# DLRM tower: last-block gather, transpose and store hand-offs, start-up table loads, and the order and size of the weight-split work

A Trainium2 kernel in raw Bass, reviewed for correctness before it was run.

## The reference

~~~python
import numpy as np
import jax
import jax.numpy as jnp
def _softmax(x, axis=-1):
    return jax.nn.softmax(x, axis=axis)
def _gelu(x):
    return jax.nn.gelu(x, approximate=True)
def _silu(x):
    return jax.nn.silu(x)
def _sigmoid(x):
    return jax.nn.sigmoid(x)
def _layernorm(x, axis=-1, eps=1e-05):
    m = jnp.mean(x, axis=axis, keepdims=True)
    v = jnp.var(x, axis=axis, keepdims=True)
    return (x - m) / jnp.sqrt(v + eps)
def _scatter_add(tgt, idx, src, axis=0):
    return tgt.at[idx].add(src)
def _segment_sum(src, seg, n):
    return jax.ops.segment_sum(src, seg, n)
kernel_name = 'mk_dlrm_tower_d1_rec_r8_887ed9'
def setup_inputs(seed: int=0):
    np.random.seed(seed)
    _w = jnp.asarray
    def _rec_inputs():
        import jax
        import jax.numpy as jnp
        _tk = jax.random.key(seed)
        ids = jnp.stack([jax.random.randint(jax.random.fold_in(_tk, 200 + f), (2048,), 0, v, jnp.int32) for f, v in enumerate([1250, 125000, 12500, 1000, 12500, 12500, 12500, 1000, 1250, 1000, 1000, 1000, 12500, 1000, 1250, 1000, 12500, 1000, 12500, 12500, 1250, 1000, 1000, 12500, 1000, 1000])], axis=1)
        tbl_0 = 0.05 * jax.random.normal(jax.random.fold_in(_tk, 500 + 0), (1250, 128), jnp.float32)
        tbl_1 = 0.05 * jax.random.normal(jax.random.fold_in(_tk, 500 + 1), (125000, 128), jnp.float32)
        tbl_2 = 0.05 * jax.random.normal(jax.random.fold_in(_tk, 500 + 2), (12500, 128), jnp.float32)
        tbl_3 = 0.05 * jax.random.normal(jax.random.fold_in(_tk, 500 + 3), (1000, 128), jnp.float32)
        tbl_4 = 0.05 * jax.random.normal(jax.random.fold_in(_tk, 500 + 4), (12500, 128), jnp.float32)
        tbl_5 = 0.05 * jax.random.normal(jax.random.fold_in(_tk, 500 + 5), (12500, 128), jnp.float32)
        tbl_6 = 0.05 * jax.random.normal(jax.random.fold_in(_tk, 500 + 6), (12500, 128), jnp.float32)
        tbl_7 = 0.05 * jax.random.normal(jax.random.fold_in(_tk, 500 + 7), (1000, 128), jnp.float32)
        tbl_8 = 0.05 * jax.random.normal(jax.random.fold_in(_tk, 500 + 8), (1250, 128), jnp.float32)
        tbl_9 = 0.05 * jax.random.normal(jax.random.fold_in(_tk, 500 + 9), (1000, 128), jnp.float32)
        tbl_10 = 0.05 * jax.random.normal(jax.random.fold_in(_tk, 500 + 10), (1000, 128), jnp.float32)
        tbl_11 = 0.05 * jax.random.normal(jax.random.fold_in(_tk, 500 + 11), (1000, 128), jnp.float32)
        tbl_12 = 0.05 * jax.random.normal(jax.random.fold_in(_tk, 500 + 12), (12500, 128), jnp.float32)
        tbl_13 = 0.05 * jax.random.normal(jax.random.fold_in(_tk, 500 + 13), (1000, 128), jnp.float32)
        tbl_14 = 0.05 * jax.random.normal(jax.random.fold_in(_tk, 500 + 14), (1250, 128), jnp.float32)
        tbl_15 = 0.05 * jax.random.normal(jax.random.fold_in(_tk, 500 + 15), (1000, 128), jnp.float32)
        tbl_16 = 0.05 * jax.random.normal(jax.random.fold_in(_tk, 500 + 16), (12500, 128), jnp.float32)
        tbl_17 = 0.05 * jax.random.normal(jax.random.fold_in(_tk, 500 + 17), (1000, 128), jnp.float32)
        tbl_18 = 0.05 * jax.random.normal(jax.random.fold_in(_tk, 500 + 18), (12500, 128), jnp.float32)
        tbl_19 = 0.05 * jax.random.normal(jax.random.fold_in(_tk, 500 + 19), (12500, 128), jnp.float32)
        tbl_20 = 0.05 * jax.random.normal(jax.random.fold_in(_tk, 500 + 20), (1250, 128), jnp.float32)
        tbl_21 = 0.05 * jax.random.normal(jax.random.fold_in(_tk, 500 + 21), (1000, 128), jnp.float32)
        tbl_22 = 0.05 * jax.random.normal(jax.random.fold_in(_tk, 500 + 22), (1000, 128), jnp.float32)
        tbl_23 = 0.05 * jax.random.normal(jax.random.fold_in(_tk, 500 + 23), (12500, 128), jnp.float32)
        tbl_24 = 0.05 * jax.random.normal(jax.random.fold_in(_tk, 500 + 24), (1000, 128), jnp.float32)
        tbl_25 = 0.05 * jax.random.normal(jax.random.fold_in(_tk, 500 + 25), (1000, 128), jnp.float32)
        _rk = jax.random.fold_in(_tk, 7)
        r_dense_features = -0.000520686 + 1.00062 * jax.random.normal(jax.random.fold_in(_rk, 101), (2048, 128), jnp.float32)
        W_top1 = 0.0405887 * jax.random.normal(jax.random.fold_in(_tk, 801), (607, 512), jnp.float32)
        W_top2 = 0.0441942 * jax.random.normal(jax.random.fold_in(_tk, 802), (512, 256), jnp.float32)
        W_top3 = 0.0625 * jax.random.normal(jax.random.fold_in(_tk, 803), (256, 1), jnp.float32)
        b_top1 = jnp.zeros((512,), jnp.float32)
        b_top2 = jnp.zeros((256,), jnp.float32)
        return (r_dense_features, ids, tbl_0, tbl_1, tbl_2, tbl_3, tbl_4, tbl_5, tbl_6, tbl_7, tbl_8, tbl_9, tbl_10, tbl_11, tbl_12, tbl_13, tbl_14, tbl_15, tbl_16, tbl_17, tbl_18, tbl_19, tbl_20, tbl_21, tbl_22, tbl_23, tbl_24, tbl_25, W_top1, b_top1, W_top2, b_top2, W_top3)
    r_dense_features, ids, tbl_0, tbl_1, tbl_2, tbl_3, tbl_4, tbl_5, tbl_6, tbl_7, tbl_8, tbl_9, tbl_10, tbl_11, tbl_12, tbl_13, tbl_14, tbl_15, tbl_16, tbl_17, tbl_18, tbl_19, tbl_20, tbl_21, tbl_22, tbl_23, tbl_24, tbl_25, W_top1, b_top1, W_top2, b_top2, W_top3 = _rec_inputs()
    def _L0_rec_setup():
        import jax, jax.numpy as jnp
        import numpy as np
        NUM_SPARSE = 26
        EMBED_DIM = 128
        BATCH = 2048
        key = jax.random.key(seed)
        k1, k2 = jax.random.split(key)
        dense_features = jax.random.normal(k1, (BATCH, EMBED_DIM), dtype=jnp.float32)
        sparse_features = jax.random.normal(k2, (BATCH, NUM_SPARSE, EMBED_DIM), dtype=jnp.float32)
        return {'dense_features': dense_features, 'sparse_features': sparse_features}
    _L0_rec_all = _L0_rec_setup()
    _L0_rec_in = {k: v for k, v in _L0_rec_all.items() if k in ()}
    del _L0_rec_all
    return {'r_dense_features': r_dense_features, 'ids': ids, 'tbl_0': tbl_0, 'tbl_1': tbl_1, 'tbl_2': tbl_2, 'tbl_3': tbl_3, 'tbl_4': tbl_4, 'tbl_5': tbl_5, 'tbl_6': tbl_6, 'tbl_7': tbl_7, 'tbl_8': tbl_8, 'tbl_9': tbl_9, 'tbl_10': tbl_10, 'tbl_11': tbl_11, 'tbl_12': tbl_12, 'tbl_13': tbl_13, 'tbl_14': tbl_14, 'tbl_15': tbl_15, 'tbl_16': tbl_16, 'tbl_17': tbl_17, 'tbl_18': tbl_18, 'tbl_19': tbl_19, 'tbl_20': tbl_20, 'tbl_21': tbl_21, 'tbl_22': tbl_22, 'tbl_23': tbl_23, 'tbl_24': tbl_24, 'tbl_25': tbl_25, 'W_top1': W_top1, 'b_top1': b_top1, 'W_top2': W_top2, 'b_top2': b_top2, 'W_top3': W_top3}
def reference(r_dense_features, ids, tbl_0, tbl_1, tbl_2, tbl_3, tbl_4, tbl_5, tbl_6, tbl_7, tbl_8, tbl_9, tbl_10, tbl_11, tbl_12, tbl_13, tbl_14, tbl_15, tbl_16, tbl_17, tbl_18, tbl_19, tbl_20, tbl_21, tbl_22, tbl_23, tbl_24, tbl_25, W_top1, b_top1, W_top2, b_top2, W_top3):
    import jax
    import jax.numpy as jnp
    def _L0_rec_ref(dense_features, sparse_features):
        import jax, jax.numpy as jnp
        import numpy as np
        NUM_SPARSE = 26
        EMBED_DIM = 128
        BATCH = 2048
        F = NUM_SPARSE + 1
        combined = jnp.concatenate([dense_features[:, None, :], sparse_features], axis=1)
        interactions = jnp.einsum('bfd,bgd->bfg', combined, combined)
        iu, ju = jnp.triu_indices(F, k=1)
        interactions_flat = interactions[:, iu, ju]
        return jnp.concatenate([dense_features, interactions_flat], axis=1)
    e = jnp.stack([tbl_0[ids[:, 0]], tbl_1[ids[:, 1]], tbl_2[ids[:, 2]], tbl_3[ids[:, 3]], tbl_4[ids[:, 4]], tbl_5[ids[:, 5]], tbl_6[ids[:, 6]], tbl_7[ids[:, 7]], tbl_8[ids[:, 8]], tbl_9[ids[:, 9]], tbl_10[ids[:, 10]], tbl_11[ids[:, 11]], tbl_12[ids[:, 12]], tbl_13[ids[:, 13]], tbl_14[ids[:, 14]], tbl_15[ids[:, 15]], tbl_16[ids[:, 16]], tbl_17[ids[:, 17]], tbl_18[ids[:, 18]], tbl_19[ids[:, 19]], tbl_20[ids[:, 20]], tbl_21[ids[:, 21]], tbl_22[ids[:, 22]], tbl_23[ids[:, 23]], tbl_24[ids[:, 24]], tbl_25[ids[:, 25]]], axis=1)
    z = _L0_rec_ref(r_dense_features, e)
    z = z.reshape(z.shape[0], -1)
    h = jnp.concatenate([z, r_dense_features], axis=1)
    h = jnp.maximum(h @ W_top1 + b_top1, 0.0)
    h = jnp.maximum(h @ W_top2 + b_top2, 0.0)
    y = h @ W_top3
    return y
_drawn_inputs = setup_inputs
def setup_inputs(seed=0):
    import zlib
    import numpy as np
    out = dict(_drawn_inputs(seed))
    spreads = {'b_top1': (0.0, 0.1), 'b_top2': (0.0, 0.1)}
    factors = {}
    for name, (base, spread) in spreads.items():
        noise = np.random.default_rng([zlib.crc32(name.encode()), seed]).standard_normal(out[name].shape)
        drawn = base * np.exp(spread * noise) if base else spread * noise
        out[name] = jnp.asarray(drawn.astype(out[name].dtype))
    for name, factor in factors.items():
        out[name] = (out[name] * factor).astype(out[name].dtype)
    return out
~~~

## The kernel before

This version passed the check below.

~~~python
from contextlib import ExitStack
import concourse.bass as bass
import numpy as np
from concourse import mybir
BATCH, FIELDS, DIM = 2048, 26, 128
FEATURES = FIELDS + 1
SMALL_ROWS = 1000
ONEHOT = [3, 7, 9, 10, 11, 13, 15, 17, 21, 22]
GATHER = [f for f in range(FIELDS) if f not in ONEHOT]
SLOTS = [0] + [1 + f for f in GATHER] + [1 + f for f in ONEHOT]
HALF = 128
BLOCK = 2 * HALF
BLOCKS = BATCH // BLOCK
HALVES = 2 * BLOCKS
SHIFTS = FEATURES // 2
PAIR_F = 9
PAIR_CHUNKS = FEATURES // PAIR_F
PAIR_ROWS = PAIR_F * SHIFTS
N1, N2 = 512, 256
QUAD, QROWS = 4, 32
GROUP_COLS = 64
PCOLS = 2 * FEATURES
TB = 2 * QROWS
def build_tower(nc, dense_t, dense_e, gather_ids, onehot_ids, tables, small_tables, row_numbers,
                identity, w1_pairs, w1_dense, b1, w2, b2, w3, out):
    f32, f32r, i32 = mybir.dt.float32, mybir.dt.float32r, mybir.dt.int32
    ALU, ACT = mybir.AluOpType, mybir.ActivationFunctionType
    NG, NO = len(GATHER), len(ONEHOT)
    GROUP = 4
    GROUPS = [(s, min(GROUP, NG - s)) for s in range(0, NG, GROUP)]
    NGR = len(GROUPS)
    TCHUNKS = 8
    TPART = SMALL_ROWS // TCHUNKS
    UNITS = [range(k, min(k + 2, NO)) for k in range(0, NO, 2)]
    NU = len(UNITS)
    SLOTS_OH = 3
    PART = TCHUNKS // 2
    IDS = 6
    BANK_ROWS = 8
    FILLS = QROWS // BANK_ROWS
    WRAP = FEATURES + SHIFTS
    EW = HALF * FEATURES
    BANDS = [(f, f + PAIR_F) for f in range(0, FEATURES, PAIR_F)]
    WRAPPED = len(BANDS)
    XCHUNKS = PAIR_CHUNKS + 1
    X_ORDER = (PAIR_CHUNKS, *range(PAIR_CHUNKS))
    K1, K2 = N1 // 128, N2 // 128
    LAST = BLOCKS - 1
    scratch = nc.dram_tensor("interaction_scratch", (FEATURES, WRAP, QUAD, TB), f32,
                             kind="Internal").ap()
    ctx = ExitStack()
    with ctx:
        def sb(name, shape, dt=f32):
            return ctx.enter_context(nc.sbuf_tensor(name, shape, dt))
        def sem(name):
            return ctx.enter_context(nc.semaphore(name))
        ident = sb("ident", [128, 128])
        rownum = sb("rownum", [TPART, TCHUNKS])
        idx = sb("idx", [128, HALVES * NG], i32)
        oh_ids = sb("oh_ids", [128, IDS, BLOCK], i32)
        rows = [sb(f"rows{e}", [128, NG, DIM]) for e in range(2)]
        emb = [sb(f"emb{e}", [128, EW]) for e in range(2)]
        tbl = [sb(f"tbl_{p}", [TPART, NO, TCHUNKS, DIM], f32r) for p in ("hi", "lo")]
        onehot = [sb(f"onehot{s}", [TPART, TCHUNKS, BLOCK], f32r) for s in range(SLOTS_OH)]
        dense = sb("dense", [128, BLOCK])
        inter = sb("inter", [128, PCOLS, TB])
        x = sb("x", [128, XCHUNKS, BLOCK])
        xr = [sb(f"x_{p}", [128, XCHUNKS, BLOCK], f32r) for p in ("hi", "lo")]
        w1r = [sb(f"w1_{p}", [128, XCHUNKS, N1], f32r) for p in ("hi", "lo")]
        w2r = [sb(f"w2_{p}", [128, K1, N2], f32r) for p in ("hi", "lo")]
        w3s = sb("w3s", [128, K2])
        b1s = sb("b1s", [128, K1])
        b2s = sb("b2s", [128, K2])
        h = sb("h", [128, 4, BLOCK])
        h1 = h[:, 0:2, :]
        h2 = h[:, 2:4, :]
        h1r = [sb(f"h1_{p}", [128, K1, BLOCK], f32r) for p in ("hi", "lo")]
        yrow = sb("yrow", [1, BLOCK])
        stage = [t[:, :, :].rearrange("p c b -> p (c b)") for t in (x, h)]
        flat = inter[:, :, :].rearrange("p g t -> p (g t)")
        stage += [flat[:, 1024 * s:1024 * (s + 1)] for s in range(2)]
        def pb(name):
            return ctx.enter_context(nc.psum_tensor(name, [128, 512], f32))
        ps_t = [pb(f"ps_t{b}") for b in range(2)]
        ps_o = [pb(f"ps_o{b}") for b in range(2)]
        ps_g = [pb(f"ps_g{b}") for b in range(2)]
        ps_m = [pb(f"ps_m{b}") for b in range(2)]
        last_l1 = [p[:, 0:BLOCK] for p in (*ps_o, *ps_t)]
        last_l2 = [p[:, 0:BLOCK] for p in ps_g]
        rownum_loaded = sem("rownum_loaded")
        ident_loaded = sem("ident_loaded")
        w3_biases_loaded = sem("w3_biases_loaded")
        stage_loaded = [sem(f"stage_loaded{s}") for s in range(len(stage))]
        idx_loaded = [sem(f"idx_loaded{s}") for s in range(2)]
        ids_loaded = [sem(f"ids_loaded{s}") for s in range(IDS)]
        dense_loaded = sem("dense_loaded")
        gathered = [[sem(f"gathered{e}_{g}") for g in range(NGR)] for e in range(2)]
        stage_hi = sem("stage_hi")
        stage_split = sem("stage_split")
        w1_dense_added = sem("w1_dense_added")
        onehot_ready = sem("onehot_ready")
        onehot_used = sem("onehot_used")
        onehot_placed = sem("onehot_placed")
        dense_placed = sem("dense_placed")
        transposed = sem("transposed")
        rows_placed = sem("rows_placed")
        gram_done = sem("gram_done")
        gram_copied = sem("gram_copied")
        inter_stored = [sem(f"inter_stored{b}") for b in range(WRAPPED + 1)]
        last_stored = [sem(f"last_stored{b}") for b in range(WRAPPED + 1)]
        x_loaded = [sem(f"x_loaded{c}") for c in range(XCHUNKS)]
        x_hi = sem("x_hi")
        x_split = sem("x_split")
        l1_done = sem("l1_done")
        h1_ready = sem("h1_ready")
        h1_split = sem("h1_split")
        l2_done = sem("l2_done")
        h2_ready = sem("h2_ready")
        l3_done = sem("l3_done")
        y_copied = sem("y_copied")
        y_stored = sem("y_stored")
        def wait(eng, s, value):
            if value > 0:
                eng.wait_ge(s, value)
        items = [(small_tables[k].rearrange("(p c) d -> p (c d)", c=TCHUNKS), TPART, TCHUNKS * DIM)
                 for k in range(NO)]
        items += [(w1_pairs[:, 0:2, :].rearrange("p c n -> p (c n)"), PAIR_ROWS, 2 * N1),
                  (w1_pairs[:, 2, :], PAIR_ROWS, N1),
                  (w1_dense.rearrange("p c n -> p (c n)"), 128, 2 * N1),
                  (w2.rearrange("p c n -> p (c n)"), 128, K1 * N2)]
        ITEMS = len(items)
        DENSE_ITEM = NO + 2
        def slot_of(n):
            return n % 4 if n < NO else (n - NO) % 2
        def users(n):
            return [m for m in range(n + 1) if slot_of(m) == slot_of(n)]
        def split_of(n):
            if n < NO:
                parts = [t[:, n, :, :].rearrange("p c d -> p (c d)") for t in tbl]
            elif n == NO:
                parts = [t[0:PAIR_ROWS, 0:2, :].rearrange("p c n -> p (c n)") for t in w1r]
            elif n == NO + 1:
                parts = [t[0:PAIR_ROWS, 2, :] for t in w1r]
            elif n == DENSE_ITEM:
                parts = [t[:, PAIR_CHUNKS, :] for t in w1r]
            else:
                parts = [t[:, :, :].rearrange("p c n -> p (c n)") for t in w2r]
            return (N1 if n in (NO + 1, DENSE_ITEM) else 1024, *parts)
        block = ctx.enter_context(nc.Block())
        def store_band(eng, i, b, quads, stored):
            f0, f1 = BANDS[b]
            g1 = min(f1 + SHIFTS, FEATURES)
            eng.wait_ge(gram_copied, 2 * FILLS * (i + 1))
            for q in quads:
                c, s = divmod(q, 2)
                p, col = GROUP_COLS * c + FEATURES * s, FEATURES * s
                eng.dma_start(scratch[f0:f1, f0 + 1:g1, q, :],
                              inter[p + f0:p + f1, col + f0 + 1:col + g1, :]).then_inc(stored[b], 16)
        def store_wrapped(eng, i, quads, stored):
            f0 = SHIFTS + 1
            eng.wait_ge(gram_copied, 2 * FILLS * (i + 1))
            for q in quads:
                c, s = divmod(q, 2)
                p, col = GROUP_COLS * c + FEATURES * s, FEATURES * s
                eng.dma_start(scratch[f0:FEATURES, FEATURES:WRAP, q, :],
                              inter[p + f0:p + FEATURES, col:col + SHIFTS, :]).then_inc(stored[WRAPPED], 16)
        def load_stage(eng, n):
            src, r, w = items[n]
            if len(users(n)) > 1:
                eng.wait_ge(stage_split, users(n)[-2] + 1)
            for p0, p1 in ((0, 112), (112, r)):
                eng.dma_start(stage[slot_of(n)][p0:p1, 0:w], src[p0:p1, :]
                             ).then_inc(stage_loaded[slot_of(n)], 16)
        def load_x(eng, i, c):
            for b in (c, WRAPPED) if c > 0 else (c,):
                if i == LAST and b >= 2:
                    eng.wait_ge(last_stored[b], 16 * QUAD)
                else:
                    eng.wait_ge(inter_stored[b], 16 * QUAD * (i + 1))
            src = bass.AP(tensor=scratch.tensor, offset=(PAIR_F * c * (WRAP + 1) + 1) * BLOCK,
                          ap=[[BLOCK, SHIFTS], [(WRAP + 1) * BLOCK, PAIR_F], [1, BLOCK]])
            eng.dma_start(x[0:PAIR_ROWS, c, :], src).then_inc(x_loaded[c], 16)
        @block.sync
        def _(sp):
            def load_ids(n):
                wait(sp, onehot_ready, 2 * (n - IDS + 1))
                i, k = divmod(n, NO)
                src = onehot_ids[i][:, BLOCK * k:BLOCK * (k + 1)]
                sp.dma_start(oh_ids[:, n % IDS, :], src.to_broadcast([128, BLOCK])
                             ).then_inc(ids_loaded[n % IDS], 16)
            def load_dense(i):
                wait(sp, dense_placed, 2 * i)
                sp.dma_start(dense[:, :], dense_e[i]).then_inc(dense_loaded, 16)
            def load_x_dense(i):
                wait(sp, x_split, XCHUNKS * i)
                if i == 0:
                    sp.wait_ge(stage_split, DENSE_ITEM + 1)
                sp.dma_start(x[:, PAIR_CHUNKS, :], dense_t[i]).then_inc(x_loaded[PAIR_CHUNKS], 16)
            def turn_interactions(i):
                load_x_dense(i)
                for b in range(len(BANDS)):
                    store_band(sp, i, b, range(QUAD), inter_stored)
                store_wrapped(sp, i, range(QUAD), inter_stored)
                load_ids(NO * (i + 1) + NO - 1)
                for c in range(PAIR_CHUNKS):
                    load_x(sp, i, c)
            def store_y(m):
                sp.wait_ge(y_copied, m + 1)
                sp.dma_start(out[m:m + 1, :], yrow[:, :]).then_inc(y_stored, 16)
            def load_idx(s, c0, c1):
                sp.dma_start(idx[:, c0:c1], gather_ids[:, c0:c1]).then_inc(idx_loaded[s], 16)
            sp.dma_start(rownum[:, :], row_numbers).then_inc(rownum_loaded, 16)
            load_idx(0, 0, 2 * NG)
            load_ids(0)
            load_ids(1)
            load_stage(sp, 2)
            load_ids(2)
            sp.dma_start(ident[:, :], identity).then_inc(ident_loaded, 16)
            load_stage(sp, 3)
            load_ids(3)
            load_dense(0)
            load_ids(4)
            load_ids(5)
            load_stage(sp, 4)
            load_ids(6)
            load_idx(1, 2 * NG, HALVES * NG)
            for n in range(5, NO):
                load_stage(sp, n)
                load_ids(n + 2)
            load_dense(1)
            for n in range(NO, ITEMS):
                load_stage(sp, n)
                load_ids(n + 2)
            for dst, src in ((w3s, w3), (b1s, b1), (b2s, b2)):
                sp.dma_start(dst[:, :], src).then_inc(w3_biases_loaded, 16)
            for n in range(ITEMS + 2, 2 * NO - 1):
                load_ids(n)
            for i in range(1, BLOCKS):
                turn_interactions(i - 1)
                if i < LAST:
                    load_dense(i + 1)
                    for n in range(NO * (i + 1), NO * (i + 2) - 1):
                        load_ids(n)
                if i >= 2:
                    store_y(i - 2)
            load_x_dense(LAST)
            store_band(sp, LAST, 0, range(0, 2), inter_stored)
            store_band(sp, LAST, 1, range(QUAD), inter_stored)
            for c in range(1, PAIR_CHUNKS):
                load_x(sp, LAST, c)
            store_y(LAST - 1)
            store_y(LAST)
            sp.wait_ge(y_stored, 16 * BLOCKS)
        @block.gpsimd
        def _(pool):
            for hh in range(HALVES):
                e = hh % 2
                if e == 0 and hh < 4:
                    pool.wait_ge(idx_loaded[hh // 2], 16)
                for g, (s, n) in enumerate(GROUPS):
                    wait(pool, transposed, NGR * (hh - 2) + g + 1)
                    for k in range(s, s + n):
                        pool.indirect_dma_start(
                            rows[e][:, k, :], None, tables[k],
                            bass.IndirectOffsetOnAxis(ap=idx[:, NG * hh + k:NG * hh + k + 1], axis=0),
                        ).then_inc(gathered[e][g], 16)
            store_wrapped(pool, LAST, range(QUAD), last_stored)
            store_band(pool, LAST, 2, range(QUAD), last_stored)
        @block.tensor
        def _(pe):
            def lookup(i, k):
                n, u = NO * i + k, NU * i + k // 2
                if i == 0:
                    pe.wait_ge(stage_split, k + 1)
                if k % 2 == 0:
                    wait(pe, onehot_placed, 2 * (u - 1))
                o = ps_o[u % 2][:, BLOCK * (k % 2):BLOCK * (k % 2 + 1)]
                for c in range(TCHUNKS):
                    if c % PART == 0:
                        pe.wait_ge(onehot_ready, 2 * n + c // PART + 1)
                    for p in range(2):
                        mm = pe.matmul(o, tbl[p][:, k, c, :], onehot[n % SLOTS_OH][:, c, :],
                                       start=(c + p == 0), stop=(c == TCHUNKS - 1 and p == 1))
                    if c % PART == PART - 1:
                        mm.then_inc(onehot_used, 1)
            def transposes(hh, g):
                e, (s, n) = hh % 2, GROUPS[g]
                q = NGR * hh + g
                pe.wait_ge(gathered[e][g], 16 * n * (hh // 2 + 1))
                wait(pe, rows_placed, q - 1)
                for k in range(n):
                    mm = pe.transpose(ps_t[q % 2][:, 128 * k:128 * (k + 1)], rows[e][:, s + k, :],
                                      ident[:, :])
                mm.then_inc(transposed, 1)
            def grams(hh):
                i, e = divmod(hh, 2)
                pe.wait_ge(rows_placed, NGR * (hh + 1))
                pe.wait_ge(onehot_placed, 2 * NU * (i + 1))
                pe.wait_ge(dense_placed, hh + 1)
                for b in range(FILLS):
                    n = FILLS * hh + b
                    wait(pe, gram_copied, n - 1)
                    for u in range(BANK_ROWS):
                        for c in range(2):
                            a = (2 * QROWS * c + 2 * (BANK_ROWS * b + u)) * FEATURES
                            mm = pe.matmul(ps_g[n % 2][GROUP_COLS * c:GROUP_COLS * c + PCOLS, PCOLS * u:PCOLS * (u + 1)],
                                           emb[e][:, a:a + PCOLS], emb[e][:, a:a + PCOLS],
                                           start=True, stop=True, tile_position=(0, GROUP_COLS * c))
                    mm.then_inc(gram_done, 1)
            def split_products(o, w, v, chunks, n, m=None):
                terms = [(c, a, b) for c in chunks for a, b in ((0, 0), (0, 1), (1, 0))]
                for t, (c, a, b) in enumerate(terms):
                    if m is not None and (a, b) == (0, 0):
                        pe.wait_ge(x_split, XCHUNKS * m + X_ORDER.index(c) + 1)
                    r = PAIR_ROWS if w is w1r and c < PAIR_CHUNKS else 128
                    mm = pe.matmul(o, w[a][0:r, c, 128 * n:128 * (n + 1)], v[b][0:r, c, :],
                                   start=(t == 0), stop=(t == len(terms) - 1))
                return mm
            def layer1(m, n):
                if n == 0:
                    wait(pe, h2_ready, K2 * m)
                    pe.wait_ge(stage_split, DENSE_ITEM + 1)
                if n == 1:
                    wait(pe, y_copied, m)
                if n >= 2:
                    pe.wait_ge(h1_ready, 2 * (K1 * m + n - 1))
                o = ps_m[n % 2][:, BLOCK * (n // 2):BLOCK * (n // 2 + 1)]
                split_products(o, w1r, xr, X_ORDER, n, m if n == 0 else None).then_inc(l1_done, 1)
            def layer2(m, n):
                if n == 0:
                    pe.wait_ge(stage_split, ITEMS)
                    pe.wait_ge(h1_split, K1 * (m + 1))
                o = ps_m[0][:, BLOCK * n:BLOCK * (n + 1)]
                split_products(o, w2r, h1r, range(K1), n).then_inc(l2_done, 1)
            def layer3(m):
                if m == 0:
                    pe.wait_ge(w3_biases_loaded, 16 * 3)
                if m == LAST:
                    pe.wait_ge(y_copied, m)
                for c in range(K2):
                    pe.wait_ge(h2_ready, K2 * m + c + 1)
                    mm = pe.matmul(ps_m[1][0:1, 0:BLOCK], w3s[:, c:c + 1], h2[:, c, :],
                                   start=(c == 0), stop=(c == K2 - 1))
                mm.then_inc(l3_done, 1)
            def last_layer1(chunks):
                for c in chunks:
                    k = X_ORDER.index(c)
                    if k == 0:
                        pe.wait_ge(rows_placed, NGR * HALVES)
                        pe.wait_ge(onehot_placed, 2 * NU * BLOCKS)
                    r = PAIR_ROWS if c < PAIR_CHUNKS else 128
                    pe.wait_ge(x_hi, XCHUNKS * LAST + k + 1)
                    for n in range(K1):
                        for a in range(2):
                            pe.matmul(last_l1[n], w1r[a][0:r, c, 128 * n:128 * (n + 1)], xr[0][0:r, c, :],
                                      start=(k + a == 0), stop=False)
                    pe.wait_ge(x_split, XCHUNKS * LAST + k + 1)
                    for n in range(K1):
                        mm = pe.matmul(last_l1[n], w1r[0][0:r, c, 128 * n:128 * (n + 1)], xr[1][0:r, c, :],
                                       start=False, stop=(k == XCHUNKS - 1))
                        if k == XCHUNKS - 1:
                            mm.then_inc(l1_done, 1)
            def last_layer2():
                pe.wait_ge(gram_copied, FILLS * HALVES)
                for c in range(K1):
                    pe.wait_ge(h1_ready, 2 * (K1 * LAST + c + 1))
                    for n in range(K2):
                        for a in range(2):
                            pe.matmul(last_l2[n], w2r[a][:, c, 128 * n:128 * (n + 1)], h1r[0][:, c, :],
                                      start=(c + a == 0), stop=False)
                    pe.wait_ge(h1_split, K1 * LAST + c + 1)
                    for n in range(K2):
                        mm = pe.matmul(last_l2[n], w2r[0][:, c, 128 * n:128 * (n + 1)], h1r[1][:, c, :],
                                       start=False, stop=(c == K1 - 1))
                        if c == K1 - 1:
                            mm.then_inc(l2_done, 1)
            def first_body():
                lookup(0, 0)
                lookup(0, 1)
                pe.wait_ge(ident_loaded, 16)
                transposes(0, 0)
                lookup(0, 2)
                lookup(0, 3)
                transposes(0, 1)
                lookup(0, 4)
                lookup(0, 5)
                transposes(0, 2)
                lookup(0, 6)
                transposes(0, 3)
                lookup(0, 7)
                transposes(1, 0)
                lookup(0, 8)
                transposes(1, 1)
                lookup(0, 9)
                transposes(1, 2)
                transposes(1, 3)
                grams(0)
                grams(1)
            def lookups(i):
                for u in range(NU):
                    lookup(i, 2 * u)
                    lookup(i, 2 * u + 1)
                    if u < NGR:
                        transposes(2 * i, u)
            def body(i):
                a, b, m = 2 * i, 2 * i + 1, i - 1
                lookups(i)
                layer1(m, 0)
                layer1(m, 1)
                transposes(b, 0)
                layer1(m, 2)
                layer1(m, 3)
                transposes(b, 1)
                grams(a)
                transposes(b, 2)
                layer2(m, 0)
                transposes(b, 3)
                layer2(m, 1)
                grams(b)
                layer3(m)
            def last_body():
                a, b, m = 2 * LAST, 2 * LAST + 1, LAST - 1
                lookups(LAST)
                layer1(m, 0)
                layer1(m, 1)
                transposes(b, 0)
                layer1(m, 2)
                layer1(m, 3)
                transposes(b, 1)
                grams(a)
                transposes(b, 2)
                layer2(m, 0)
                transposes(b, 3)
                grams(b)
                layer2(m, 1)
                layer3(m)
            first_body()
            for i in range(1, LAST):
                body(i)
            last_body()
            pe.wait_ge(inter_stored[0], 16 * QUAD * BLOCKS)
            last_layer1([PAIR_CHUNKS])
            last_layer1(range(PAIR_CHUNKS))
            last_layer2()
            layer3(LAST)
        @block.scalar
        def _(act):
            def split_hi(n):
                w, hi, lo = split_of(n)
                s = slot_of(n)
                act.wait_ge(stage_loaded[s], 32 * len(users(n)))
                if n == DENSE_ITEM:
                    act.wait_ge(w1_dense_added, 1)
                nc.scalar.activation(hi, stage[s][0:items[n][1], 0:w], ACT.Copy).then_inc(stage_hi, 1)
            def emb_view(e):
                return emb[e][:, :].rearrange("d (r f) -> d r f", f=FEATURES)
            def place_onehot(i, u):
                n = len(UNITS[u])
                act.wait_ge(onehot_used, 2 * (NO * i + 2 * u + n))
                f = 1 + NG + 2 * u
                for e in range(2):
                    if u == 0:
                        wait(act, gram_done, FILLS * (2 * i - 1 + e))
                    src = ps_o[(NU * i + u) % 2][:, 0:BLOCK * n].rearrange(
                        "d (k e r) -> d e k r", k=n, e=2)[:, e, :, :]
                    dst = emb_view(e)[:, :, f:f + n].rearrange("d r k -> d k r")
                    nc.scalar.activation(dst, src, ACT.Copy).then_inc(onehot_placed, 1)
            def place_dense(i):
                act.wait_ge(dense_loaded, 16 * (i + 1))
                for e in range(2):
                    wait(act, gram_done, FILLS * (2 * i - 1 + e))
                    nc.scalar.activation(emb_view(e)[:, :, 0], dense[:, HALF * e:HALF * (e + 1)], ACT.Copy
                                         ).then_inc(dense_placed, 1)
            def place_rows(hh, g):
                if g == 0:
                    wait(act, gram_done, FILLS * (hh - 1))
                s, n = GROUPS[g]
                q = NGR * hh + g
                act.wait_ge(transposed, q + 1)
                src = ps_t[q % 2][:, 0:128 * n].rearrange("d (k r) -> d r k", r=128)
                nc.scalar.activation(emb_view(hh % 2)[:, :, 1 + s:1 + s + n], src, ACT.Copy
                                     ).then_inc(rows_placed, 1)
            def copy_grams(hh):
                i, e = divmod(hh, 2)
                if e == 0:
                    for stored in inter_stored:
                        wait(act, stored, 16 * QUAD * i)
                    if i == 0:
                        act.wait_ge(stage_split, NO)
                for b in range(FILLS):
                    n = FILLS * hh + b
                    act.wait_ge(gram_done, n + 1)
                    src = ps_g[n % 2][:, 0:BANK_ROWS * PCOLS].rearrange("p (t g) -> p g t", g=PCOLS)
                    t = QROWS * e + BANK_ROWS * b
                    nc.scalar.activation(inter[:, :, t:t + BANK_ROWS], src, ACT.Copy).then_inc(gram_copied, 1)
            def split_x_hi(m, chunks):
                for c in chunks:
                    r = 128 if c == PAIR_CHUNKS else PAIR_ROWS
                    act.wait_ge(x_loaded[c], 16 * (m + 1))
                    if c == PAIR_CHUNKS:
                        wait(act, l1_done, K1 * m)
                    nc.scalar.activation(xr[0][0:r, c, :], x[0:r, c, :], ACT.Copy).then_inc(x_hi, 1)
            def relu1(m, n, src):
                wait(act, h1_split, K1 * m + n - 1)
                if n == 0:
                    wait(act, l2_done, K2 * m)
                if m + n == 0:
                    act.wait_ge(stage_split, ITEMS)
                    act.wait_ge(w3_biases_loaded, 16 * 3)
                nc.scalar.activation(h1[:, n % 2, :], src, ACT.Relu, bias=b1s[:, n:n + 1]
                                     ).then_inc(h1_ready, 1)
                nc.scalar.activation(h1r[0][:, n, :], src, ACT.Relu, bias=b1s[:, n:n + 1]
                                     ).then_inc(h1_ready, 1)
            def relus1(m, pair):
                for n in pair:
                    act.wait_ge(l1_done, K1 * m + n + 1)
                    relu1(m, n, ps_m[n % 2][:, BLOCK * (n // 2):BLOCK * (n // 2 + 1)])
            def relus2(m):
                wait(act, l3_done, m)
                act.wait_ge(l2_done, K2 * (m + 1))
                for n in range(K2):
                    nc.scalar.activation(h2[:, n, :], ps_m[0][:, BLOCK * n:BLOCK * (n + 1)],
                                         ACT.Relu, bias=b2s[:, n:n + 1]).then_inc(h2_ready, 1)
            def copy_y(m):
                act.wait_ge(l3_done, m + 1)
                wait(act, y_stored, 16 * m)
                nc.scalar.activation(yrow[:, :], ps_m[1][0:1, 0:BLOCK], ACT.Copy).then_inc(y_copied, 1)
            def first_body():
                act.wait_ge(idx_loaded[0], 16)
                load_stage(act, 0)
                load_stage(act, 1)
                for k in range(4):
                    split_hi(k)
                place_onehot(0, 0)
                place_rows(0, 0)
                place_dense(0)
                split_hi(4)
                split_hi(5)
                place_onehot(0, 1)
                place_rows(0, 1)
                split_hi(6)
                split_hi(7)
                place_onehot(0, 2)
                place_rows(0, 2)
                split_hi(8)
                split_hi(9)
                place_rows(0, 3)
                place_onehot(0, 3)
                place_rows(1, 0)
                place_rows(1, 1)
                place_onehot(0, 4)
                place_rows(1, 2)
                place_rows(1, 3)
                split_hi(NO)
                copy_grams(0)
                split_hi(NO + 1)
                split_hi(DENSE_ITEM)
                copy_grams(1)
                split_hi(DENSE_ITEM + 1)
            def place_lookups(i):
                for u in range(NU):
                    place_onehot(i, u)
                    if u < NGR:
                        place_rows(2 * i, u)
                    if u == 0:
                        place_dense(i)
                        if i > 1:
                            copy_y(i - 2)
                    if u == NGR - 1:
                        split_x_hi(i - 1, X_ORDER)
            def body(i):
                a, b, m = 2 * i, 2 * i + 1, i - 1
                place_lookups(i)
                relus1(m, (0, 1))
                place_rows(b, 0)
                relus1(m, (2, 3))
                place_rows(b, 1)
                copy_grams(a)
                place_rows(b, 2)
                place_rows(b, 3)
                relus2(m)
                copy_grams(b)
            def last_body():
                a, b, m = 2 * LAST, 2 * LAST + 1, LAST - 1
                place_lookups(LAST)
                relus1(m, (0, 1))
                place_rows(b, 0)
                relus1(m, (2, 3))
                place_rows(b, 1)
                split_x_hi(LAST, X_ORDER[:1])
                copy_grams(a)
                place_rows(b, 2)
                place_rows(b, 3)
                copy_grams(b)
                store_band(act, LAST, 0, range(2, QUAD), inter_stored)
                relus2(m)
                copy_y(m)
                load_x(act, LAST, 0)
            def last_relus():
                split_x_hi(LAST, X_ORDER[1:])
                for n in range(K1):
                    act.wait_ge(l1_done, K1 * LAST + n + 1)
                    relu1(LAST, n, last_l1[n])
                act.wait_ge(l3_done, LAST)
                for n in range(K2):
                    act.wait_ge(l2_done, K2 * LAST + n + 1)
                    nc.scalar.activation(h2[:, n, :], last_l2[n], ACT.Relu, bias=b2s[:, n:n + 1]
                                         ).then_inc(h2_ready, 1)
            first_body()
            for i in range(1, LAST):
                body(i)
            last_body()
            last_relus()
            copy_y(LAST)
        @block.vector
        def _(dve):
            def split_lo(n):
                r = items[n][1]
                w, hi, lo = split_of(n)
                s = stage[slot_of(n)]
                dve.wait_ge(stage_hi, n + 1)
                nc.vector.tensor_tensor(lo, s[0:r, 0:w], hi.bitcast(f32), ALU.subtract
                                        ).then_inc(stage_split, 1)
            def add_dense_weights():
                s = stage[slot_of(DENSE_ITEM)]
                dve.wait_ge(stage_loaded[slot_of(DENSE_ITEM)], 32 * len(users(DENSE_ITEM)))
                nc.vector.tensor_tensor(s[:, 0:N1], s[:, 0:N1], s[:, N1:2 * N1], ALU.add
                                        ).then_inc(w1_dense_added, 1)
            def make_onehot(n):
                dve.wait_ge(ids_loaded[n % IDS], 16 * (n // IDS + 1))
                for c in range(TCHUNKS):
                    if c % PART == 0:
                        wait(dve, onehot_used, 2 * (n - SLOTS_OH) + c // PART + 1)
                    op = nc.vector.tensor_scalar(onehot[n % SLOTS_OH][:, c, :], oh_ids[0:TPART, n % IDS, :],
                                                 rownum[:, c:c + 1], None, ALU.is_equal)
                    if c % PART == PART - 1:
                        op.then_inc(onehot_ready, 1)
            def split_x_lo(m, places):
                for k in places:
                    c = X_ORDER[k]
                    r = 128 if c == PAIR_CHUNKS else PAIR_ROWS
                    dve.wait_ge(x_hi, XCHUNKS * m + k + 1)
                    nc.vector.tensor_tensor(xr[1][0:r, c, :], x[0:r, c, :],
                                            xr[0][0:r, c, :].bitcast(f32), ALU.subtract
                                            ).then_inc(x_split, 1)
            def split_h1_lo(m, chunks):
                for n in chunks:
                    dve.wait_ge(h1_ready, 2 * (K1 * m + n + 1))
                    nc.vector.tensor_tensor(h1r[1][:, n, :], h1[:, n % 2, :],
                                            h1r[0][:, n, :].bitcast(f32), ALU.subtract
                                            ).then_inc(h1_split, 1)
            for b in range(2):
                nc.vector.memset(ps_g[b][:, :], 0.0)
            dve.wait_ge(rownum_loaded, 16)
            make_onehot(0)
            for k in range(NO):
                if k + 1 < NO:
                    make_onehot(k + 1)
                split_lo(k)
            make_onehot(NO)
            split_lo(NO)
            make_onehot(NO + 1)
            split_lo(NO + 1)
            add_dense_weights()
            make_onehot(NO + 2)
            split_lo(DENSE_ITEM)
            for i in range(1, BLOCKS):
                n = NO * i
                make_onehot(n + 3)
                if i == 1:
                    split_lo(DENSE_ITEM + 1)
                make_onehot(n + 4)
                for k in range(5, NO):
                    make_onehot(n + k)
                split_x_lo(i - 1, range(XCHUNKS))
                if i < LAST:
                    make_onehot(n + NO)
                split_h1_lo(i - 1, (0, 1))
                split_h1_lo(i - 1, (2, 3))
                if i < LAST:
                    make_onehot(n + NO + 1)
                    make_onehot(n + NO + 2)
            split_x_lo(LAST, range(XCHUNKS))
            split_h1_lo(LAST, range(K1))
def kernel(**inputs):
    import concourse.bacc as bacc
    from concourse.bass_utils import run_bass_kernel_spmd
    a = {k: np.asarray(v) for k, v in inputs.items()}
    order = np.arange(BLOCK).reshape(2, 2, 2, QROWS).transpose(2, 0, 3, 1).reshape(-1)
    ids = a["ids"].reshape(BLOCKS, BLOCK, FIELDS)[:, order, :]
    gather_ids = ids[..., GATHER].reshape(BLOCKS, 2, HALF, len(GATHER)).transpose(2, 0, 1, 3).reshape(
        HALF, HALVES * len(GATHER))
    onehot_ids = ids[..., ONEHOT].transpose(0, 2, 1)
    dense_t = a["r_dense_features"].reshape(BLOCKS, BLOCK, DIM).transpose(0, 2, 1)
    w1 = a["W_top1"]
    row_of, n = {}, DIM
    for f in range(FEATURES):
        for g in range(f + 1, FEATURES):
            row_of[f, g] = n
            n += 1
    pairs = [row_of[tuple(sorted((SLOTS[f], SLOTS[(f + k) % FEATURES])))]
             for c in range(PAIR_CHUNKS) for k in range(1, SHIFTS + 1)
             for f in range(PAIR_F * c, PAIR_F * (c + 1))]
    w1_pairs = w1[pairs].reshape(PAIR_CHUNKS, PAIR_ROWS, N1).transpose(1, 0, 2)
    w1_dense = np.stack([w1[:DIM], w1[n:]], axis=1)
    named = {
        "dense_t": dense_t,
        "dense_e": dense_t[:, :, order],
        "gather_ids": gather_ids,
        "onehot_ids": onehot_ids.reshape(BLOCKS, 1, len(ONEHOT) * BLOCK),
        "tables": [a[f"tbl_{f}"] for f in GATHER],
        "small_tables": [a[f"tbl_{f}"] for f in ONEHOT],
        "row_numbers": np.arange(SMALL_ROWS, dtype=np.float32).reshape(SMALL_ROWS // 8, 8),
        "identity": np.eye(128, dtype=np.float32),
        "w1_pairs": w1_pairs,
        "w1_dense": w1_dense,
        "b1": a["b_top1"].reshape(N1 // 128, 128).T,
        "w2": a["W_top2"].reshape(N1 // 128, 128, N2).transpose(1, 0, 2),
        "b2": a["b_top2"].reshape(N2 // 128, 128).T,
        "w3": a["W_top3"].reshape(N2 // 128, 128).T,
    }
    nc = bacc.Bacc("TRN2", target_bir_lowering=False, num_devices=1, dynamic_dma_scratch_size=4096)
    arrays = {}
    def declare(name, array):
        array = np.ascontiguousarray(array)
        arrays[name] = array
        return nc.dram_tensor(name, array.shape, mybir.dt.from_np(array.dtype), kind="ExternalInput").ap()
    args = {}
    for name, v in named.items():
        args[name] = ([declare(f"{name}_{n}", t) for n, t in enumerate(v)] if isinstance(v, list)
                      else declare(name, v))
    args["out"] = nc.dram_tensor("out", (BLOCKS, BLOCK), mybir.dt.float32, kind="ExternalOutput").ap()
    build_tower(nc, **args)
    result = run_bass_kernel_spmd(nc, [arrays], core_ids=[0])
    return result.results[0]["out"].reshape(BATCH, 1)
~~~

## The change

The change shortens both ends of a pipelined embedding-interaction-MLP kernel. At the tail, the last gathered field gets its own semaphore and a spare PSUM bank. Its three group mates can then be transposed early, and the wrapped-pair stores move from the GpSimd queue to the ScalarE queue. At the start, SyncE issues all table loads, in the order they are used. The VectorE weight splits are cut into 256-column pieces, and one-hot builds and Gram copies are moved ahead of weight preparation.

~~~diff
--- before.py
+++ after.py
@@ -103,12 +103,14 @@
         onehot_placed = sem("onehot_placed")
         dense_placed = sem("dense_placed")
         transposed = sem("transposed")
         rows_placed = sem("rows_placed")
+        last_gathered = sem("last_gathered")
+        last_transposed = sem("last_transposed")
         gram_done = sem("gram_done")
         gram_copied = sem("gram_copied")
         inter_stored = [sem(f"inter_stored{b}") for b in range(WRAPPED + 1)]
-        last_stored = [sem(f"last_stored{b}") for b in range(WRAPPED + 1)]
+        last_stored = sem("last_stored")
         x_loaded = [sem(f"x_loaded{c}") for c in range(XCHUNKS)]
         x_hi = sem("x_hi")
         x_split = sem("x_split")
         l1_done = sem("l1_done")
@@ -154,17 +156,17 @@
             for q in quads:
                 c, s = divmod(q, 2)
                 p, col = GROUP_COLS * c + FEATURES * s, FEATURES * s
                 eng.dma_start(scratch[f0:f1, f0 + 1:g1, q, :],
-                              inter[p + f0:p + f1, col + f0 + 1:col + g1, :]).then_inc(stored[b], 16)
-        def store_wrapped(eng, i, quads, stored):
+                              inter[p + f0:p + f1, col + f0 + 1:col + g1, :]).then_inc(stored, 16)
+        def store_wrapped(eng, i, quads):
             f0 = SHIFTS + 1
             eng.wait_ge(gram_copied, 2 * FILLS * (i + 1))
             for q in quads:
                 c, s = divmod(q, 2)
                 p, col = GROUP_COLS * c + FEATURES * s, FEATURES * s
                 eng.dma_start(scratch[f0:FEATURES, FEATURES:WRAP, q, :],
-                              inter[p + f0:p + FEATURES, col:col + SHIFTS, :]).then_inc(stored[WRAPPED], 16)
+                              inter[p + f0:p + FEATURES, col:col + SHIFTS, :]).then_inc(inter_stored[WRAPPED], 16)
         def load_stage(eng, n):
             src, r, w = items[n]
             if len(users(n)) > 1:
                 eng.wait_ge(stage_split, users(n)[-2] + 1)
@@ -172,10 +174,10 @@
                 eng.dma_start(stage[slot_of(n)][p0:p1, 0:w], src[p0:p1, :]
                              ).then_inc(stage_loaded[slot_of(n)], 16)
         def load_x(eng, i, c):
             for b in (c, WRAPPED) if c > 0 else (c,):
-                if i == LAST and b >= 2:
-                    eng.wait_ge(last_stored[b], 16 * QUAD)
+                if (i, b) == (LAST, 2):
+                    eng.wait_ge(last_stored, 16 * QUAD)
                 else:
                     eng.wait_ge(inter_stored[b], 16 * QUAD * (i + 1))
             src = bass.AP(tensor=scratch.tensor, offset=(PAIR_F * c * (WRAP + 1) + 1) * BLOCK,
                           ap=[[BLOCK, SHIFTS], [(WRAP + 1) * BLOCK, PAIR_F], [1, BLOCK]])
@@ -198,10 +200,10 @@
                 sp.dma_start(x[:, PAIR_CHUNKS, :], dense_t[i]).then_inc(x_loaded[PAIR_CHUNKS], 16)
             def turn_interactions(i):
                 load_x_dense(i)
                 for b in range(len(BANDS)):
-                    store_band(sp, i, b, range(QUAD), inter_stored)
-                store_wrapped(sp, i, range(QUAD), inter_stored)
+                    store_band(sp, i, b, range(QUAD), inter_stored[b])
+                store_wrapped(sp, i, range(QUAD))
                 load_ids(NO * (i + 1) + NO - 1)
                 for c in range(PAIR_CHUNKS):
                     load_x(sp, i, c)
             def store_y(m):
@@ -211,12 +213,14 @@
                 sp.dma_start(idx[:, c0:c1], gather_ids[:, c0:c1]).then_inc(idx_loaded[s], 16)
             sp.dma_start(rownum[:, :], row_numbers).then_inc(rownum_loaded, 16)
             load_idx(0, 0, 2 * NG)
             load_ids(0)
+            load_stage(sp, 0)
             load_ids(1)
-            load_stage(sp, 2)
+            load_stage(sp, 1)
             load_ids(2)
             sp.dma_start(ident[:, :], identity).then_inc(ident_loaded, 16)
+            load_stage(sp, 2)
             load_stage(sp, 3)
             load_ids(3)
             load_dense(0)
             load_ids(4)
@@ -243,10 +247,10 @@
                         load_ids(n)
                 if i >= 2:
                     store_y(i - 2)
             load_x_dense(LAST)
-            store_band(sp, LAST, 0, range(0, 2), inter_stored)
-            store_band(sp, LAST, 1, range(QUAD), inter_stored)
+            store_band(sp, LAST, 0, range(0, 2), inter_stored[0])
+            store_band(sp, LAST, 1, range(QUAD), inter_stored[1])
             for c in range(1, PAIR_CHUNKS):
                 load_x(sp, LAST, c)
             store_y(LAST - 1)
             store_y(LAST)
@@ -262,10 +266,10 @@
                     for k in range(s, s + n):
                         pool.indirect_dma_start(
                             rows[e][:, k, :], None, tables[k],
                             bass.IndirectOffsetOnAxis(ap=idx[:, NG * hh + k:NG * hh + k + 1], axis=0),
-                        ).then_inc(gathered[e][g], 16)
-            store_wrapped(pool, LAST, range(QUAD), last_stored)
+                        ).then_inc(last_gathered if (hh, k) == (HALVES - 1, NG - 1) else gathered[e][g], 16)
+            pool.wait_ge(inter_stored[0], 16 * QUAD * BLOCKS)
             store_band(pool, LAST, 2, range(QUAD), last_stored)
         @block.tensor
         def _(pe):
             def lookup(i, k):
@@ -291,8 +295,20 @@
                 for k in range(n):
                     mm = pe.transpose(ps_t[q % 2][:, 128 * k:128 * (k + 1)], rows[e][:, s + k, :],
                                       ident[:, :])
                 mm.then_inc(transposed, 1)
+            def last_transposes():
+                e, g, (s, n) = 1, NGR - 1, GROUPS[-1]
+                q = NGR * HALVES - 1
+                pe.wait_ge(gathered[e][g], 16 * (n * BLOCKS - 1))
+                pe.wait_ge(rows_placed, q - 1)
+                for k in range(n - 1):
+                    mm = pe.transpose(ps_t[q % 2][:, 128 * k:128 * (k + 1)], rows[e][:, s + k, :],
+                                      ident[:, :])
+                mm.then_inc(transposed, 1)
+                pe.wait_ge(h1_ready, 2 * K1 * LAST)
+                pe.wait_ge(last_gathered, 16)
+                pe.transpose(ps_m[1][:, 0:128], rows[e][:, NG - 1, :], ident[:, :]).then_inc(last_transposed, 1)
             def grams(hh):
                 i, e = divmod(hh, 2)
                 pe.wait_ge(rows_placed, NGR * (hh + 1))
                 pe.wait_ge(onehot_placed, 2 * NU * (i + 1))
@@ -429,9 +445,9 @@
                 transposes(b, 1)
                 grams(a)
                 transposes(b, 2)
                 layer2(m, 0)
-                transposes(b, 3)
+                last_transposes()
                 grams(b)
                 layer2(m, 1)
                 layer3(m)
             first_body()
@@ -479,8 +495,16 @@
                 act.wait_ge(transposed, q + 1)
                 src = ps_t[q % 2][:, 0:128 * n].rearrange("d (k r) -> d r k", r=128)
                 nc.scalar.activation(emb_view(hh % 2)[:, :, 1 + s:1 + s + n], src, ACT.Copy
                                      ).then_inc(rows_placed, 1)
+            def place_last_rows():
+                s, n = GROUPS[-1]
+                q = NGR * HALVES - 1
+                act.wait_ge(transposed, q + 1)
+                src = ps_t[q % 2][:, 0:128 * (n - 1)].rearrange("d (k r) -> d r k", r=128)
+                nc.scalar.activation(emb_view(1)[:, :, 1 + s:s + n], src, ACT.Copy)
+                act.wait_ge(last_transposed, 1)
+                nc.scalar.activation(emb_view(1)[:, :, NG], ps_m[1][:, 0:128], ACT.Copy).then_inc(rows_placed, 1)
             def copy_grams(hh):
                 i, e = divmod(hh, 2)
                 if e == 0:
                     for stored in inter_stored:
@@ -525,11 +549,8 @@
                 act.wait_ge(l3_done, m + 1)
                 wait(act, y_stored, 16 * m)
                 nc.scalar.activation(yrow[:, :], ps_m[1][0:1, 0:BLOCK], ACT.Copy).then_inc(y_copied, 1)
             def first_body():
-                act.wait_ge(idx_loaded[0], 16)
-                load_stage(act, 0)
-                load_stage(act, 1)
                 for k in range(4):
                     split_hi(k)
                 place_onehot(0, 0)
                 place_rows(0, 0)
@@ -553,10 +574,10 @@
                 place_rows(1, 3)
                 split_hi(NO)
                 copy_grams(0)
                 split_hi(NO + 1)
+                copy_grams(1)
                 split_hi(DENSE_ITEM)
-                copy_grams(1)
                 split_hi(DENSE_ITEM + 1)
             def place_lookups(i):
                 for u in range(NU):
                     place_onehot(i, u)
@@ -589,14 +610,15 @@
                 place_rows(b, 1)
                 split_x_hi(LAST, X_ORDER[:1])
                 copy_grams(a)
                 place_rows(b, 2)
-                place_rows(b, 3)
+                place_last_rows()
                 copy_grams(b)
-                store_band(act, LAST, 0, range(2, QUAD), inter_stored)
+                store_band(act, LAST, 0, range(2, QUAD), inter_stored[0])
+                store_wrapped(act, LAST, range(QUAD))
                 relus2(m)
+                load_x(act, LAST, 0)
                 copy_y(m)
-                load_x(act, LAST, 0)
             def last_relus():
                 split_x_hi(LAST, X_ORDER[1:])
                 for n in range(K1):
                     act.wait_ge(l1_done, K1 * LAST + n + 1)
@@ -618,10 +640,12 @@
                 r = items[n][1]
                 w, hi, lo = split_of(n)
                 s = stage[slot_of(n)]
                 dve.wait_ge(stage_hi, n + 1)
-                nc.vector.tensor_tensor(lo, s[0:r, 0:w], hi.bitcast(f32), ALU.subtract
-                                        ).then_inc(stage_split, 1)
+                for c in range(0, w, BLOCK):
+                    op = nc.vector.tensor_tensor(lo[:, c:c + BLOCK], s[0:r, c:c + BLOCK],
+                                                 hi[:, c:c + BLOCK].bitcast(f32), ALU.subtract)
+                op.then_inc(stage_split, 1)
             def add_dense_weights():
                 s = stage[slot_of(DENSE_ITEM)]
                 dve.wait_ge(stage_loaded[slot_of(DENSE_ITEM)], 32 * len(users(DENSE_ITEM)))
                 nc.vector.tensor_tensor(s[:, 0:N1], s[:, 0:N1], s[:, N1:2 * N1], ALU.add
@@ -657,13 +681,13 @@
                 if k + 1 < NO:
                     make_onehot(k + 1)
                 split_lo(k)
             make_onehot(NO)
+            make_onehot(NO + 1)
             split_lo(NO)
-            make_onehot(NO + 1)
+            make_onehot(NO + 2)
             split_lo(NO + 1)
             add_dense_weights()
-            make_onehot(NO + 2)
             split_lo(DENSE_ITEM)
             for i in range(1, BLOCKS):
                 n = NO * i
                 make_onehot(n + 3)
~~~

## The check

The check is the build for the chip, then a run in the instruction-level simulator with its race detector on. The run must end, and the outputs must be finite and agree with the reference within bounds. The ways it can end:

A. it passes
B. a data race: two accesses to the same memory (SBUF, PSUM or DRAM) that nothing orders, a PSUM bank conflict among them
C. a semaphore race: a wait that different increments can meet, or an increment or clear that is not ordered with a wait and can change what the wait sees
D. deadlock or hang: instructions wait on each other for ever, whether the build finds the cycle, the simulator stops, or the run times out
E. NaN or inf turns up in an output or on the way
F. wrong values: finite, but they differ from the reference by more than the check allows
G. a read of memory that was never written or still holds another tile's data, or an access out of bounds
H. the build refuses the kernel: no space, an operand or instruction that the hardware rules do not allow, or a check of the builder such as low-precision accumulation
I. the chip stops the program with an error

## The review, before the run

Constants: NG=16, NO=10, NGR=4, HALVES=16, BLOCKS=8, LAST=7, FILLS=4, K1=4, QUAD=4.

**Spare bank `ps_m[1]` (least trusted).** `last_transposes` writes `ps_m[1][:, 0:128]`.
- Earlier readers are `copy_y(5)` and the ReLUs of m=6. `layer1(6,1)` waits `y_copied` ≥ 6. `pe.wait_ge(h1_ready, 2 * K1 * LAST)` is 56, which is 7 blocks × 4 chunks × 2 increments, so every m=6 ReLU has read its bank.
- The next writer is `layer3(6)`. It follows `grams(15)`, which waits `rows_placed` ≥ 64, and the 64th increment sits on the activation that reads `ps_m[1]`.
- No accumulation group is open in that bank. `layer2` uses `ps_m[0]`.

**Gather counts.** `gathered[1][3]` receives 8×4−1 = 31 increments of 16, and the wait is `16 * (n * BLOCKS - 1)` = 496, the full total. The 32nd gather raises `last_gathered` to 16, which PE waits for. Its destination `rows[1][:, 15, :]` was last read by `transposes(13,3)`, and Pool waits `transposed` ≥ 56.

**`transposed` and `rows_placed`.** Each still ends at 64. The write to `ps_t[1]` (q=63) waits `rows_placed` ≥ 62, so q=61 has been evacuated.

**`place_last_rows`.** Features 13..15 come from `ps_t[1][:, 0:384]` and feature 16 from `ps_m[1]`, which match slots 1+12..1+15. The first activation has no increment. The second follows it on the same in-order engine and carries it, as `make_onehot` already does on VectorE. `last_layer1` reuses `ps_t[1]` only after `rows_placed` ≥ 64.

**Store semaphores.**
- `inter_stored[0]`: 7×64, plus 32 from SP and 32 from ACT, gives 512.
- `inter_stored[WRAPPED]`: 7×64 from SP plus 64 from ACT gives 512, the value `load_x(sp, LAST, 1)` and `load_x(sp, LAST, 2)` wait for.
- `last_stored`: 64 from Pool, matching the `(LAST, 2)` branch.
- ACT's final increments cannot satisfy an earlier 448 wait. ACT has already waited for 448 in `copy_grams(14)` and for block 6's `x_loaded`, which follows SP's waits.

**Scratch and `x` reuse.** ACT's wrapped store follows its block 6 `x_loaded` waits, so the old reads are complete. `load_x(act, LAST, 0)` now precedes `copy_y(6)`. It needs SP's band 0 stores, which follow `load_x_dense(LAST)` and its wait of `x_split` ≥ 28, so VectorE has finished with `x`. Chunk 0 reads rows 0–8 only, with g at most 21, so it needs no wrapped data.

**Tail deadlock.**
- Pool's new wait of 512 on `inter_stored[0]` needs SP and ACT stores. Both precede any wait on Pool.
- SP reaches its last stores after `store_y(5)`, which needs `copy_y(5)` in ACT's `place_lookups(7)`.
- `copy_y(6)` needs `y_stored` ≥ 96, supplied by `store_y(5)`.

**Start-up.** SP loads stages 0–3 without waits. `load_stage(4)` waits `stage_split` ≥ 1, which depends only on earlier loads. Removing ACT's `idx_loaded` wait is harmless because Pool keeps its own.

**VectorE reorder.**
- `make_onehot(11)` needs `onehot_used` ≥ 18, from `lookup(0,8)`, and `load_ids(11)`. Neither needs `split_lo(10)`.
- `make_onehot(12)` needs `onehot_used` ≥ 20 and `load_ids(12)`, which is issued before `load_stage(11)`. Neither needs `split_lo(11)`.
- `copy_grams(1)` before `split_hi(DENSE_ITEM)` needs only Gram work that does not wait on the dense weights. It writes `inter` after `stage_split` ≥ 10.

**Sliced `split_lo`.** Widths 1024 and 512 divide by 256. The increment is on the last piece, and VectorE runs in order. `stage_split` still rises once per item, to 14. Partitions and float32r views are unchanged.

**Signatures and capacity.** Every `store_band` call now passes one semaphore, and every `store_wrapped` call drops the argument. Semaphores fall by one net, and no buffer is added.

**Numerics.** The same products are accumulated in the same order.

Chances: A 91%, B 3%, C 2%, D 2%, E 0.3%, F 0.7%, G 0.4%, H 0.5%, I 0.1%.

Forecast: A.

## The result

The version passed the check. It also gave the right result on a Trainium2 chip.

## Why

The check passed and the chip result was right. No runs with parts left out are shown, so the reasons below come from the code. Every slip named below is not run.

**Split gather group.** `gathered[1][3]` counts four gathers in each of eight odd halves, less the one moved to `last_gathered`: 31 gathers, or 496. `pe.wait_ge(gathered[e][g], 16 * (n * BLOCKS - 1))` asks for exactly that, so only full completion of all 31 can meet it. Had the last gather kept the old semaphore, 496 of 512 could have been reached by partial counts from different gathers. The Trainium skill's DMA page describes this hazard for transfers that share a semaphore.

**Borrowed PSUM bank.** `ps_m[1]` last held `layer1(6,1)` and `layer1(6,3)`. The wait `pe.wait_ge(h1_ready, 2 * K1 * LAST)` is 56, and the m=6 ReLUs bring the count to exactly 56. The order is in fact doubled. `layer2(m, 0)` comes earlier on PE and waits `h1_split` ≥ 28, and VectorE gives its 28th increment only after waiting `h1_ready` ≥ 56.

The next writer, `layer3(6)`, follows `grams(15)`, which waits `rows_placed` ≥ 64. That last increment is on the activation that reads `ps_m[1]`. On the first activation of `place_last_rows` instead, it could have released the first two fills of `grams(15)` before feature 16 was placed. `layer3(6)` would still have waited for `h2_ready` from `relus2(6)`, which follows the read of the bank on ScalarE.

**No cycle in that hand-off.** On PE, `transposes(13,3)` comes before `last_transposes`. Pool's last gather waits `transposed` ≥ 56, which `transposes(13,3)` supplies. So when PE waits on `last_gathered`, Pool needs nothing from later PE code. ScalarE waits on `last_transposed` after the ReLUs and `place_rows` calls that PE needs.

**Stores moved between queues.** `inter_stored[WRAPPED]` now reaches 512 from seven blocks on SyncE and the last on ScalarE. Earlier waits stop at 448. Before issuing its own stores, ScalarE has waited for 448 in `copy_grams(14)`. It has also waited for block 6's `x_loaded`, which SyncE's 448 waits precede. The same waits protect block 6's reads of `scratch`.

`load_x` was changed to match: only `(i, b) == (LAST, 2)` looks at `last_stored`. With the old test `b >= 2`, the wrapped wait would have followed the wrong semaphore, since nothing on Pool stores the wrapped part any more.

**Pool's added wait.** On SyncE, the two band 0 stores come before `load_x(sp, LAST, 2)`, the wait that needs Pool's band 2. On ScalarE, the other two come before `load_x(act, LAST, 0)`, which needs band 0 only. Pool's wait for 512 therefore has both suppliers ahead of anything that waits for band 2.

**Start-up order.** `make_onehot(12)` now precedes `split_lo(11)` on VectorE. SyncE issues `load_ids(12)` after `load_stage(10)`, which needs `stage_split` ≥ 9, and before `load_stage(11)`. `split_lo(8)` comes earlier on VectorE, so the wait can be met. `onehot_used` ≥ 20 comes from `lookup(0,9)`, which needs `split_lo(9)`, also earlier.

**Sliced splits.** The pieces cover widths 1024 and 512 exactly, and only the last increments `stage_split`. An increment per piece would have let `load_stage` overwrite a stage slot still being read.

No run without the explicit `h1_ready` wait is shown, and the evidence does not settle whether the kernel became faster.

## On a chip

A simulator pass does not by itself show that transfers from the three issuing queues, or uncounted instructions closed by a later increment on the same engine, finish safely at the chip's own timings. Here the stated Trainium2 run gave the right result, but it is one outcome and does not cover every timing. For the transfers this rests on the skill's DMA page, which lets the engines of a transfer finish independently; for the uncounted instructions it rests on the code alone.

## The review in hindsight

The forecast was right. The deciding steps were the two counts: "31 increments of 16", matched to a wait of 496, and the final `rows_placed` increment tied to the activation that reads `ps_m[1]`. Together with the `h1_ready` value of 56, they closed the new semaphore and the borrowed bank.

There is one loose statement. "Both precede any wait on Pool" is too broad, because SyncE and ScalarE depend on Pool's gathers much earlier, through PE. What holds is narrower: both stores precede any wait on Pool's band 2 store, and the gathers lie ahead of Pool's new wait.

The review rightly named the `h1_ready` wait for the m=6 ReLUs. It did not mention that `layer2(m, 0)`, one call earlier on PE, already implies it through `h1_split`.

## What to carry to other kernels

When one transfer is taken out of a counted group, recompute both totals and check that each wait asks for the full sum of what remains. When a PSUM bank is borrowed, find its last reader before and its next writer after, and name the semaphore value that separates each pair. When a store moves to another queue, follow its semaphore to every waiter, and check that the new issuer cannot raise the count before earlier waits have been met.
